# A change to a kernel

A Trainium2 kernel in raw Bass. Each change is traced through the code before it is run; then its result is given, and at the end why.

## The inputs

From the reference program:

~~~python
kernel_name = 'mk_cond_resid_d4_seqx_r4_d2e8c6'
~~~

The reference program's inputs, by name, type and shape:

~~~text
x: float32 [64, 64, 1024]
itok_B_0_15: int32 [64]
itok_B_0_2: int32 [64]
itok_B_0_7: int32 [64]
L0_cond_weights: float32 [16, 64, 64]
L1_cond_W: float32 [1024, 1024]
L1_cond_lora_A: float32 [5, 1024, 32]
L1_cond_lora_B_w: float32 [1024, 32]
L2_cond_weight: float32 [16, 1024, 1024]
L3_cond_W: float32 [1024, 1024]
L3_cond_Wr: float32 [8, 1024]
L3_cond_A: float32 [8, 16, 1024]
L3_cond_B: float32 [8, 1024, 16]
~~~

## The kernel

This version passes the check below. Parts that the changes do not touch are left out, as marked.

~~~python
from contextlib import ExitStack
import concourse.bass as bass
from concourse import mybir
ALU = mybir.AluOpType
ACT = mybir.ActivationFunctionType
F32 = mybir.dt.float32
F32R = mybir.dt.float32r
F16 = mybir.dt.float16
BF16 = mybir.dt.bfloat16
I32 = mybir.dt.int32
U32 = mybir.dt.uint32
X = mybir.AxisListType.X
ABSMAX = bass.bass_isa.ReduceOp.absmax
P = 128
EXPONENT = 0x7F800000
HI, LO = 0, 1
# ... lines 17 to 21 left out
WCHUNK = 2048
def cond_stack_kernel(nc, x, ids, W0, W1, A1, B1, W2, W3, A3, B3, shape_consts, out):
    B, C, D = x.shape
    NT = B * C // P
    K = D // P
# ... lines 27 to 32 left out
    NA = W2.shape[0]
    WN = K * D
    BANK = 512
    HALVES = D // BANK
    assert 2 * C == P and NT * 2 == B and B >= 4 * NA
    with ExitStack() as ctx:
# ... lines 39 to 42 left out
        def sem(name):
            return ctx.enter_context(nc.semaphore(name))
        w1 = sb("w1", [P, 2, WN], F16)
        w3 = sb("w3", [P, 2, WN], F16)
        w2 = sb("w2", [P, 2 * 2 * WN], F16)
        raw = sb("raw", [P, WN], F32)
        a1 = sb("a1", [P, 2, K * N1], F16)
        a3 = sb("a3", [P, 2, K * N3], F16)
        b1 = sb("b1", [3 * R1, D], F32R)
# ... lines 52 to 55 left out
        parts = sb("parts", [P, 2, D], F16)
        xT = [sb(f"x{n}T", [P, 2, K, P], F16) for n in (1, 2, 3)]
        identh = sb("identh", [P, P], F16)
        consts = sb("consts", [P, P + B + 1], F32)
        ident, iotar, iotac = consts[:, 0:P], consts[0:B, P:P + B], consts[0:B, P + B:P + B + 1]
        iotae = consts[:, P:P + NE]
        ones = sb("ones", [1, P], F32)
# ... lines 63 to 69 left out
        W1_, A1_, W3_, A3_, SLOT = 0, 1, 2, 3, 4
        FROM_A1, FROM_A3, FROM_W1 = 4, 5, 6
        partmax = sb("partmax", [P, 10], F32)
        wmax = sb("wmax", [P, 2], F32)
        wall = sb("wall", [P, 1], F32)
        wrow = sb("wrow", [1, 1], F32)
        onecol = sb("onecol", [P, 1], F32)
        waited = sb("waited", [P, 1], F32)
# ... lines 78 to 88 left out
        lowT = sb("lowT", [3 * R1, P], F32R)
# ... lines 90 to 101 left out
        def in_parts(rows, cols, dt=F32):
# ... lines 103 to 111 left out
        before = in_parts(B, B)
# ... lines 113 to 127 left out
        VARIANT, N_1, N_2, R_1, R_2, AD_1, AD_2, SL_1, SL_2, NCTL = range(10)
        ctlf = raw[0:1, 0:NCTL * (NT + 1)].rearrange("p (n t) -> p n t", n=NCTL)
        ctl = sb("ctl", [1, NCTL, NT + 1], I32)
# ... lines 131 to 137 left out
        a1raw = over_w3_f32[:, 0:K * N1]
        a3raw = over_w3_f32[:, WCHUNK:WCHUNK + K * N3]
        w1raw = w2[:, 2 * WN:4 * WN].bitcast(F32)
        b1raw = xT[1][0:3 * R1].rearrange("p a k n -> p (a k n)").bitcast(F32)
        b3raw = xT[2][:, :, :, :].rearrange("p a k n -> p (a k n)").bitcast(F32)
        psY = ps("psY", [P, D], F32)
        psZ = ps("psZ", [P, D], F32)
# ... lines 145 to 152 stand in the diff
        same_ready, counted, order_ready, ordered = (
            sem(n) for n in ("same_ready", "counted", "order_ready", "ordered"))
# ... lines 155 to 157 left out
        w1_loaded = [sem(f"w1_loaded{c}") for c in range(WN // WCHUNK)]
        raw_loaded = [sem(f"raw_loaded{c}") for c in range(WN // WCHUNK)]
# ... lines 160 to 166 left out
        route_chain = sem("route_chain")
        wmax_ready = sem("wmax_ready")
# ... lines 169 to 174 stand in the diff
        b1_ready, b3_ready = sem("b1_ready"), sem("b3_ready")
        whi_ready = sem("whi_ready")
        wlo_ready = sem("wlo_ready")
# ... lines 178 to 180 left out
        l0_done, l1_done, l2_done, l3_done = (sem(f"l{n}_done") for n in range(4))
# ... lines 182 to 185 left out
        lo_ready = [sem(f"lo{n}_ready") for n in (1, 2, 3)]
        hi_ready = [sem(f"hi{n}_ready") for n in (1, 2, 3)]
        xT_done = [sem(f"x{n}T_done") for n in (1, 2, 3)]
        xT_ready = [sem(f"x{n}T_ready") for n in (1, 2, 3)]
        low_masked, low_ready, lowT_copied = sem("low_masked"), sem("low_ready"), sem("lowT_copied")
        top_ready, exp_ready, hg_ready, hgT_copied = (
            sem(n) for n in ("top_ready", "exp_ready", "hg_ready", "hgT_copied"))
# ... lines 193 to 201 left out
        NCHUNK = WN // WCHUNK
        AT_A1, AT_W1, AT_E, AT_A3, AT_W3 = range(5)
        BY_TENSOR = 5
        UNITS = NCHUNK
        def at_adapter(prior):
            return prior + BY_TENSOR - 1
        def split_before(prior):
            return prior * NCHUNK + NCHUNK
        def new_adapter(engine, u, which):
            flag, r, sl = ((N_1, R_1, SL_1), (N_2, R_2, SL_2))[which]
            return (engine.value_load(ctl[0:1, flag, bass.ds(u, 1)], min_val=0, max_val=1),
                    engine.value_load(ctl[0:1, r, bass.ds(u, 1)], min_val=0, max_val=NT),
                    engine.value_load(ctl[0:1, sl, bass.ds(u, 1)], min_val=0, max_val=1))
        def has_second(engine, u):
            return engine.value_load(ctl[0:1, N_2, bass.ds(u, 1)], min_val=0, max_val=1)
        def is_last(u):
            return isinstance(u, int) and u == NT - 1
        def x3_of(u):
            return xin if is_last(u) else x3
# ... lines 221 to 227 stand in the diff
        def raw_chunks(before):
            return [(semaphore, before * 16 + 16) for semaphore in raw_loaded]
        SMALL_CHUNKS = 2
        ROW_AT, CAST_AT = 2 * P, 3 * P
        block = ctx.enter_context(nc.Block())
        @block.sync
        def _(sp):
            def load_x(u, batch_of):
                if not (isinstance(u, int) and u == 0):
                    sp.wait_ge(x_ready[0], u)
                for h in range(2):
                    b = batch_of(h)
                    rows = slice(h * C, h * C + C)
                    sp.dma_start(xin[rows, :], x[bass.ds(b, 1)].rearrange("b c d -> (b c) d")
                                 ).then_inc(x_loaded, 16)
            def load_w0(u, adapter_of):
                for h in range(2):
                    rows = slice(h * C, h * C + C)
                    sp.dma_start(w0[rows, rows], W0[bass.ds(adapter_of(h), 1)].rearrange("a c d -> (a c) d")
                                 ).then_inc(w0_loaded, 16)
# ... lines 248 to 265 stand in the diff
                    cols = slice(c * WCHUNK, c * WCHUNK + WCHUNK)
                    sp.dma_start(raw[:, cols], W2[bass.ds(a, 1)].rearrange("a p n -> (a p) n")[:, cols]
                                 ).then_inc(raw_loaded[c], 16)
            def load_w3():
                for c in range(NCHUNK):
                    cols = slice(c * WCHUNK, c * WCHUNK + WCHUNK)
                    sp.wait_ge(whi_ready, c + 1)
                    sp.wait_ge(wlo_ready, c + 1)
                    sp.dma_start(w1raw[:, cols], W3[:, cols]).then_inc(w1_loaded[c], 16)
            def store(u):
                sp.wait_ge(out_ready, u + 1)
# ... lines 277 to 280 left out
            for n in range(3):
                sp.dma_start(idcol[:, n:n + 1], ids[n].rearrange("(b o) -> b o", o=1)).then_inc(ids_loaded, 16)
            sp.dma_start(idrow[:, :], ids[0].partition_broadcast(B)).then_inc(ids_loaded, 16)
            sp.dma_start(consts[:, :], shape_consts).then_inc(ids_loaded, 16)
            sp.dma_start(a1raw, A1.rearrange("p k n -> p (k n)")).then_inc(a_loaded[0], 16)
            def load_w1(c):
                cols = slice(c * WCHUNK, c * WCHUNK + WCHUNK)
                sp.dma_start(w1raw[:, cols], W1[:, cols]).then_inc(w1_loaded[c], 16)
            load_w1(0)
            load_w1(1)
            sp.wait_ge(batch_ready, 2)
# ... lines 292 to 294 left out
            for i in range(3):
                sp.dma_start(b1raw[i * R1:i * R1 + R1, :], B1).then_inc(b1_loaded, 16)
            sp.wait_ge(ctl_ready, 1)
            load_first_adapter()
            tile_loads(1)
            sp.dma_start(a3raw, A3.rearrange("p k n -> p (k n)")).then_inc(a_loaded[1], 16)
# ... lines 301 to 314 stand in the diff
        @block.gpsimd
        def _(pool):
            def over_partitions(c):
                pool.wait_ge(wmax_ready, c + 1)
                nc.gpsimd.tensor_tensor(wmax[:, 1:2], wmax[:, 0:1], onecol[:, :], ALU.mult)
                pool.drain()
# ... lines 321 to 335 stand in the diff
                for c in chunks:
                    at, m = c * WCHUNK, min(n, c * WCHUNK + WCHUNK)
                    nc.scalar.activation(dst(at, m), src[:, at:m], ACT.Copy, scale=scale_ap).then_inc(done, 1)
            def bound_chunk(c, src, n, loaded, over, column, adds=1):
                at, m = c * WCHUNK, min(n, c * WCHUNK + WCHUNK)
# ... lines 341 to 347 stand in the diff
                        act.wait_ge(wscale_ready, i)
                    else:
                        act.wait_ge(partmax_ready, i * UNITS + c)
                    bound_chunk(c, raw, WN, raw_chunks(prior)[c], over, c)
                act.drain()
            def high_chunks(slot, chunks):
                high_parts(chunks, raw, lambda c, m: w2[:, bass.ds(slot * (2 * WN) + c, m - c)], WN,
                           wscale[:, bass.ds(slot + SLOT, 1)], whi_ready)
            def high_adapter(prior, slot, chunks):
                act.wait_ge(wscale_ready, at_adapter(prior) + 1)
                high_chunks(slot, chunks)
# ... lines 359 to 361 left out
            def high_part(n, u):
                act.wait_ge(scale_ready[n], u + 1)
                if not (isinstance(u, int) and u == 0 and n == 0):
                    act.wait_ge(*parts_before(n, u))
                nc.scalar.activation(parts[:, HI, :], (x1, x2, x3_of(u))[n], ACT.Copy, scale=scale[:, n:n + 1]
                                     ).then_inc(hi_ready[n], 1)
            def row_bound(n, u):
                act.wait_ge(x_ready[n], u + 1)
                over = xT_of(n, u)[:, HI].rearrange("p k n -> p (k n)").bitcast(BF16)
                nc.scalar.activation(over, (x1, x2, x3_of(u))[n], ACT.Abs, scale=2.0 ** -MEAN,
                                     accum_out=rowmax[:, n:n + 1]).then_inc(bound_ready[n], 1)
            def parts_before(n, u):
                before, v = {0: (1, u - 1), 1: (2, u - 1), 2: (0, u + 1)}[n]
                if n == 1 and isinstance(u, int) and u == 0:
                    before, v = 0, 0
                if is_last(u) and n == 2:
                    before, v = 1, u
                return (xT_done[before], v + 1) if on_tensor(before, v) else (xT_ready[before], v * 16 + 16)
            def copy_transposed(n, u):
                act.wait_ge(xT_done[n], u + 1)
                nc.scalar.copy(xT_of(n, u)[:, HI], psT[:, HI])
                nc.scalar.copy(xT_of(n, u)[:, LO], psT[:, LO]).then_inc(xT_ready[n], 16)
# ... lines 384 to 395 stand in the diff
            def copy_hgT(u):
                act.wait_ge(hgT_done, u + 1)
                nc.scalar.copy(hgT[:, :, :], psU[:, 0:2 * P].rearrange("p (a n) -> p a n", a=2)).then_inc(hgT_copied, 1)
# ... lines 399 to 408 stand in the diff
                act.wait_ge(wscale_ready, AT_W1 + 1)
                high_parts(chunks, w1raw, lambda c, m: w1[:, HI, c:m], WN, wscale[:, W1_:W1_ + 1], whi_ready)
            def high_w3(chunks):
                act.wait_ge(wscale_ready, AT_W3 + 1)
                high_parts(chunks, w1raw, lambda c, m: w3[:, HI, c:m], WN, wscale[:, W3_:W3_ + 1], fixed_hi)
# ... lines 414 to 438 left out
            act.drain().then_inc(tile_whi, 2)
            bound_chunk(0, a3raw, K * N3, (a_loaded[1], 16), over_w3(4), FROM_A3, UNITS)
            act.wait_ge(wscale_ready, AT_A3)
            act.wait_ge(partmax_ready, AT_W3 * UNITS)
# ... lines 443 to 445 left out
            high_small(AT_A3, a3raw, a3, K * N3, A3_)
            act.wait_ge(fixed_lo, 2)
            high_w3([0])
            high_part(2, 0)
            high_w3([1])
            copy_transposed(2, 0)
# ... lines 452 to 502 stand in the diff
        def _(dve):
            def scale_from(maxima, e, f, chain, base):
# ... lines 505 to 510 left out
            def weight_max(i, column, pieces=NCHUNK):
                dve.wait_ge(partmax_ready, i * UNITS + UNITS)
                nc.vector.tensor_reduce(wmax[:, 0:1], partmax[:, column:column + pieces], X, ALU.max).then_inc(wmax_ready, 1)
            def weight_scale_of(i, maxima, col):
                base = i * WLINKS
                scale_from(maxima, wexpo[:, :], wflip[:, :], wprep_chain, base)
                at = bass.ds(col, 1)
                nc.vector.tensor_scalar(winv[:, at], wexpo[:, :], 2.0 ** TOP / SCALE_MAX, 2.0 ** -TOP,
                                        ALU.max, ALU.mult).then_inc(wprep_chain, 1)
                nc.vector.tensor_scalar(winvtop[:, at], wexpo[:, :], 2.0 ** TOP / SCALE_MAX, 2.0 ** (-TOP - XTOP),
                                        ALU.max, ALU.mult).then_inc(wprep_chain, 1)
                nc.vector.tensor_scalar(wscale[:, at], wflip[:, :], 2.0 ** (TOP - 1), SCALE_MAX,
                                        ALU.mult, ALU.min).then_inc(wscale_ready, 1)
            def weight_scale_by_tensor(i, col, column=0, pieces=NCHUNK):
                weight_max(i, column, pieces)
                dve.wait_ge(wrow_done, i + 1)
# ... lines 527 to 533 stand in the diff
                dve.wait_ge(wprep_chain, i * WLINKS + WLINKS)
                dve.wait_ge(wscale_ready, i + 1)
                for j in chunks:
                    c, m = j * WCHUNK, min(n, j * WCHUNK + WCHUNK)
# ... lines 538 to 540 left out
            def split_adapter(i, prior, slot, chunks):
                low_parts(i, raw, lambda c, m: w2[:, bass.ds(slot * (2 * WN) + c, m - c)],
                          lambda c, m: w2[:, bass.ds(slot * (2 * WN) + (WN + c), m - c)], WN,
# ... lines 544 to 554 stand in the diff
            def split_rows(n, u):
                split_scale(n, u)
                split_low(n, u)
            def rows_of(n, u):
                return (x1, x2, x3_of(u))[n]
            def row_bound(n, u):
                dve.wait_ge(x_ready[n], u + 1)
                nc.vector.tensor_reduce(rowmax[:, n:n + 1], rows_of(n, u), X, ALU.max, apply_absolute_value=True
                                        ).then_inc(bound_ready[n], 1)
            def row_scale(n, u):
                base = u * ROWLINKS
                dve.wait_ge(bound_ready[n], u + 1)
                e, f = expo[:, n:n + 1], flip[:, n:n + 1]
                scale_from(rowmax[:, n:n + 1], e, f, scale_chain[n], base)
                nc.vector.tensor_scalar(scale[:, n:n + 1], f, 2.0 ** (XTOP - 1), SCALE_MAX,
                                        ALU.mult, ALU.min).then_inc(scale_ready[n], 1)
            def split_scale(n, u):
                row_bound(n, u)
                row_scale(n, u)
            def row_unscale(n, u):
# ... lines 575 to 586 left out
            def split_low(n, u):
                src = rows_of(n, u)
                if n != 1 and not (isinstance(u, int) and u == 0):
                    row_unscale(n, u)
                if n == 2:
                    nc.vector.tensor_scalar(inv3[:, :], expo[:, n:n + 1], 2.0 ** XTOP / SCALE_MAX,
                                            winvtop[:, A3_:A3_ + 1], ALU.max, ALU.mult).then_inc(inv3_ready, 1)
                dve.wait_ge(hi_ready[n], u + 1)
                dve.wait_ge(scale_ready[n], u + 1)
                nc.vector.scalar_tensor_tensor(out=parts[:, LO, :], in0=src, scalar=scale[:, n:n + 1],
                                               in1=parts[:, HI, :], op0=ALU.mult, op1=ALU.subtract
                                               ).then_inc(lo_ready[n], 1)
            def add_x1(u):
                dve.wait_ge(l0_done, u + 1)
                nc.vector.tensor_tensor(x1, psZ[:, :], xin, ALU.add).then_inc(x_ready[0], 1)
            def make_x2(u):
                add_x2(u)
                split_rows(1, u)
            def add_x2(u):
                dve.wait_ge(l1_done, u + 1)
# ... lines 607 to 612 left out
            def add_x3(u, first):
                dve.wait_ge(l2_done, u + 1)
                dve.wait_ge(unscale_ready[1], u + 1)
                if not (first or is_last(u)):
                    dve.wait_ge(stored, u * 32)
                nc.vector.scalar_tensor_tensor(out=x3_of(u), in0=psZ[:, :], scalar=unscale[:, 1:2], in1=x2,
                                               op0=ALU.mult, op1=ALU.add).then_inc(x_ready[2], 1)
            def make_out(u):
                dve.wait_ge(l3_done, u + 1)
                dve.wait_ge(unscale_ready[2], u + 1)
                nc.vector.scalar_tensor_tensor(out=x3_of(u), in0=psY[:, :], scalar=unscale_of(2, u), in1=x3_of(u),
                                               op0=ALU.mult, op1=ALU.add).then_inc(out_ready, 1)
            def make_low(u):
# ... lines 626 to 631 left out
                nc.vector.tensor_reduce(low[:, :], lowm[:, :, :], X, ALU.add).then_inc(low_chain, 1)
# ... lines 633 to 639 left out
            def make_gates(u):
                choose_experts(u)
                weigh_experts(u)
                gate_rows(u)
            def choose_experts(u):
# ... lines 645 to 653 left out
                dve.drain()
# ... lines 655 to 678 left out
            def gate_rows(u):
# ... lines 680 to 684 left out
                dve.wait_ge(hg_chain, u * 2 + 1)
                nc.vector.tensor_copy(hgp[:, HI, :], hg[:, :]).then_inc(hg_chain, 1)
# ... lines 687 to 728 stand in the diff
                links[0] += 1
                dve.wait_ge(route_chain, links[0])
            nc.vector.memset(ones[:, :], 1.0)
# ... lines 732 to 761 left out
            nc.vector.tensor_scalar(diag[:, :], ident[0:B, 0:B], keycol[:, 0:1], None, ALU.mult).then_inc(order_ready, 1)
# ... lines 763 to 795 left out
            nc.vector.tensor_copy(ctl[:, :, :], ctlf[:, :, :]).then_inc(ctl_ready, 1)
# ... lines 797 to 819 left out
            def copy_low_transposed(n, u):
                dve.wait_ge(xT_done[n], u + 1)
                nc.vector.tensor_copy(xT[n][:, LO], psT[:, LO]).then_inc(xT_ready[n], 8)
# ... lines 823 to 845 left out
            dve.drain().then_inc(tile_wlo, 2)
# ... lines 847 to 851 left out
            fixed_low(AT_A3, a3raw, K * N3, a3, A3_, fixed_hi, 1, fixed_lo)
            add_x3(0, True)
            split_scale(2, 0)
            low_w3([0])
            split_low(2, 0)
            dve.wait_ge(wprep_chain, AT_W3 * WLINKS + WLINKS)
            row_unscale(2, 0)
# ... lines 859 to 879 stand in the diff
                pe.wait_ge(x_loaded, (u + 1) * 32)
                pe.wait_ge(w0_loaded, (u + 1) * 32)
                if tiles_before == 1:
                    pe.wait_ge(x_ready[0], 1)
                elif tiles_before == 2:
                    pe.wait_ge(x_ready[2], u - 1)
                for n in range(HALVES):
                    cols = slice(n * BANK, n * BANK + BANK)
                    last = nc.tensor.matmul(psZ[:, cols], w0[:, :], xin[:, cols], start=True, stop=True)
                last.then_inc(l0_done, 1)
# ... lines 890 to 894 left out
            def over_partitions(i):
                pe.wait_ge(wmax_ready, i + 1)
                nc.tensor.transpose(psU[0:1, ROW_AT:ROW_AT + P], wmax[:, 0:1], ident).then_inc(wrow_done, 1)
                pe.wait_ge(wrowmax_ready, i + 1)
                nc.tensor.matmul(psU[:, CAST_AT:CAST_AT + 1], ones[:, :], wrow[:, :], start=True, stop=True
                                 ).then_inc(wcast_done, 1)
            def transposes(n, u):
                pe.wait_ge(hi_ready[n], u + 1)
                pe.wait_ge(lo_ready[n], u + 1)
                if (n, u) != (0, 0):
                    pe.wait_ge(*copied_before(n, u))
                for part in (HI, LO):
                    for k in range(K):
                        last = nc.tensor.transpose(psT[:, part, k, :], parts[:, part, k * P:k * P + P], identh[:, :])
                last.then_inc(xT_done[n], 1)
            def projection(xt, w, n, done):
                for k in range(K):
                    for i, (xp, wp) in enumerate(PASSES):
                        last = nc.tensor.matmul(psS[:, 0:n], xt[:, xp, k, :], w[:, wp, k * n:k * n + n],
                                                start=(k == 0 and i == 0), stop=(k == K - 1 and i == 2))
                last.then_inc(done, 1)
            def product(xt, w, n, blocks):
                for k in blocks:
                    for i, (xp, wp) in enumerate(PASSES):
                        nc.tensor.matmul(psY[:, n * BANK:n * BANK + BANK], xt[:, xp, k, :],
                                         w[:, wp, k * D + n * BANK:k * D + n * BANK + BANK],
                                         start=(k == 0 and i == 0), stop=False)
# ... lines 922 to 928 stand in the diff
                                            start=False, stop=(i == len(terms) - 1))
                if n == HALVES - 1:
                    last.then_inc(done, 1)
            def low_transpose(t):
# ... lines 933 to 942 stand in the diff
                    pe.wait_ge(hg_ready, t - 1)
# ... lines 944 to 957 stand in the diff
                    pe.wait_ge(low_ready, v + 2)
                projection(xT_of(2, v), a3, N3, la3_done)
            def gated_transposes(v, x2_next=True):
# ... lines 961 to 963 left out
                for part in (HI, LO):
                    last = nc.tensor.transpose(psU[:, part * P:part * P + P], hgp[:, part, :].bitcast(F32), ident)
                last.then_inc(hgT_done, 1)
            def low_rank3(v, n):
                pe.wait_ge(hgT_copied, v + 1)
                low_rank(n, [(hgT[:, xp, :], b3[:, wp, :]) for xp, wp in PASSES], l3_done)
            def layer3(v, first):
# ... lines 971 to 976 left out
                for c in range(NCHUNK):
                    if first:
# ... lines 979 to 987 stand in the diff
                    low_rank3(v, n)
# ... lines 989 to 998 stand in the diff
                                if v < 2:
                                    last = nc.tensor.matmul(psZ[:, cols], xT[1][:, xp, k, :], weights2(v, wp, k, n),
                                                            start=start, stop=stop)
                                else:
                                    for h, slot in enumerate((v - 2, 3 - v)):
                                        rows = slice(h * C, h * C + C)
                                        last = nc.tensor.matmul(psZ[rows, cols], xT[1][:, xp, k, rows],
                                                                weights2(slot, wp, k, n), start=start, stop=stop)
                        if n == HALVES - 1:
                            last.then_inc(l2_done, 1)
            def layer2_first():
                pe.wait_ge(xT_ready[1], 16)
                pe.wait_ge(x_ready[0], 2)
                for c in range(NCHUNK):
                    pe.wait_ge(whi_ready, NCHUNK + c + 1)
                    pe.wait_ge(wlo_ready, NCHUNK + c + 1)
                    for n in range(HALVES):
                        for k in blocks_of(c):
                            for i, (xp, wp) in enumerate(PASSES):
                                last = nc.tensor.matmul(psZ[:, n * BANK:n * BANK + BANK], xT[1][:, xp, k, :],
                                                        weights2(0, wp, k, n),
                                                        start=(k == 0 and i == 0), stop=(k == K - 1 and i == 2))
                last.then_inc(l2_done, 1)
            def variant_of(t):
                return pe.value_load(ctl[0:1, VARIANT, bass.ds(t, 1)], min_val=0, max_val=3)
            def layer2(t, variant, x1_next):
                pe.wait_ge(xT_ready[1], t * 16 + 16)
                pe.wait_ge(tile_whi, t + 1)
# ... lines 1027 to 1034 stand in the diff
            nc.tensor.matmul(psS[0:B, B:2 * B], allones[:, :], diag[:, :], start=True, stop=True).then_inc(ordered, 1)
            pe.wait_ge(keys_ready, 1)
            for n in range(4):
                last = nc.tensor.matmul(psS[0:1, (n + 2) * B:(n + 3) * B], vals[:, n:n + 1], perm1h[:, :],
                                        start=True, stop=True)
            last.then_inc(sorted_done, 1)
            pe.wait_ge(ctl_ready, 1)
            for n, row in enumerate((srt[:, 2, :], srt[:, 3, :], parity[:, :])):
                for h in range(2):
                    last = nc.tensor.matmul(psU[h * C:h * C + C, n * NT:n * NT + NT], ones[:, 0:C],
                                            row.rearrange("p (t h) -> p h t", h=2)[:, h, :], start=True, stop=True)
            last.then_inc(tok_done, 1)
# ... lines 1047 to 1052 left out
            pe.wait_ge(xT_ready[0], 16)
            projection(xT[0], a1, N1, la1_done)
            for c in range(NCHUNK):
                pe.wait_ge(whi_ready, c + 1)
                pe.wait_ge(wlo_ready, c + 1)
                for n in range(HALVES):
# ... lines 1059 to 1065 stand in the diff
            layer2_first()
            over_partitions(AT_A3)
            over_partitions(AT_W3)
            transposes(0, 1)
            variant = variant_of(1)
# ... lines 1071 to 1073 left out
            with pe.Fori(2, NT - 1) as t:
                variant = variant_of(t)
# ... lines 1076 to 1078 left out
            last_t = NT - 1
            variant = variant_of(last_t)
            layer1(last_t, 2)
            projection3(last_t - 1)
            pe.wait_ge(x_ready[1], last_t + 1)
            product(xT[2], w3, 0, range(K))
            gated_transposes(last_t - 1)
            layer2(last_t, variant, False)
            product(xT[2], w3, 1, range(K))
            transposes(2, last_t)
            for n in range(HALVES):
                low_rank3(last_t - 1, n)
# ... lines 1091 to 1099 stand in the diff
    import concourse.bacc as _bacc
    import numpy as _np
# ... lines 1102 to 1104 left out
    b, c, d = x.shape
# ... lines 1106 to 1110 left out
    nl, _, r1 = inputs["L1_cond_lora_A"].shape
    ne, r3, _ = inputs["L3_cond_A"].shape
# ... lines 1113 to 1143 left out
~~~

## The check

Each version is built for the chip and then run in the instruction-level simulator with its race detector on. The run must end, and the outputs must be finite and agree with the reference within bounds. A version can fail by a data race, a semaphore race, a deadlock, NaN or inf, wrong values, a read of memory that it has not written, or a refusal by the build. The simulator fills memory that was never written with NaN and refuses most reads of bytes that still belong to an earlier tile.

## Change 1, to the kernel above

~~~diff
--- before.py
+++ after.py
@@ -145,8 +145,7 @@
         psT = ps("psT", [P, 2, K, P], F16)
         psS = ps("psS", [P, BANK], F32)
         psU = ps("psU", [P, BANK], F32)
-        over_x1T, over_x2T, over_x3T = (
-            xT[n][:, :, :, :].rearrange("p a k n -> p (a k n)").bitcast(BF16) for n in range(3))
+        over_x1T, over_x3T = (xT[n][:, :, :, :].rearrange("p a k n -> p (a k n)").bitcast(BF16) for n in (0, 2))
         def over_w3(place):
             return w3[:, :, :].rearrange("p a n -> p (a n)")[:, place * WCHUNK:place * WCHUNK + WCHUNK].bitcast(BF16)
         ids_loaded = sem("ids_loaded")
@@ -169,6 +168,9 @@
         wall_ready = sem("wall_ready")
         wrow_done, wrowmax_ready, wcast_done = sem("wrow_done"), sem("wrowmax_ready"), sem("wcast_done")
         wscale_ready = sem("wscale_ready")
+        tmax_ready, trow_done, trowmax_ready, tcast_done = (
+            sem(n) for n in ("tmax_ready", "trow_done", "trowmax_ready", "tcast_done"))
+        transpose_due = sem("transpose_due")
         partmax_ready = sem("partmax_ready")
         fixed_hi, fixed_lo = sem("fixed_hi"), sem("fixed_lo")
         b_chain = sem("b_chain")
@@ -221,7 +223,7 @@
         def xT_of(n, u):
             return xT[0] if n == 2 and is_last(u) else xT[n]
         def on_tensor(n, u):
-            return n == 2 or isinstance(u, int) and (u == 0 or n == 0 and u == 1)
+            return isinstance(u, int) and (u == 0 or n == 0 and u == 1 or n == 2 and is_last(u))
         def unscale_of(n, u):
             column = 3 if n == 2 and is_last(u) else n
             return unscale[:, column:column + 1]
@@ -248,18 +250,12 @@
             def tile_loads(u):
                 load_x(u, lambda h: sp.value_load(batch[0:1, bass.ds(2 * u + h, 1)], min_val=0, max_val=B - 1))
                 load_w0(u, lambda h: sp.value_load(w0id[0:1, bass.ds(2 * u + h, 1)], min_val=0, max_val=W2.shape[0] - 1))
-            def load_adapter(u, which):
-                flag, r, ad = ((N_1, R_1, AD_1), (N_2, R_2, AD_2))[which]
-                n = sp.value_load(ctl[0:1, flag, bass.ds(u, 1)], min_val=0, max_val=1)
-                prior = sp.value_load(ctl[0:1, r, bass.ds(u, 1)], min_val=0, max_val=W2.shape[0] - 1)
-                a = sp.value_load(ctl[0:1, ad, bass.ds(u, 1)], min_val=0, max_val=W2.shape[0] - 1)
-                with sp.If(n > 0):
-                    for c in range(NCHUNK):
-                        cols = slice(c * WCHUNK, c * WCHUNK + WCHUNK)
-                        sp.wait_ge(whi_ready, split_before(prior) - NCHUNK + c + 1)
-                        sp.wait_ge(wlo_ready, split_before(prior) - NCHUNK + c + 1)
-                        sp.dma_start(raw[:, cols], W2[bass.ds(a, 1)].rearrange("a p n -> (a p) n")[:, cols]
-                                     ).then_inc(raw_loaded[c], 16)
+            def transpose_parts(n, u):
+                sp.wait_ge(hi_ready[n], u + 1)
+                sp.wait_ge(lo_ready[n], u + 1)
+                sp.sem_inc(transpose_due, 1)
+                sp.dma_start(xT_of(n, u)[:, :, :, :].rearrange("p a k n -> p (a k) n"),
+                             parts[:, :, :].rearrange("p a n -> p (a n)"), transpose=True).then_inc(xT_ready[n], 16)
             def load_first_adapter():
                 a = sp.value_load(ctl[0:1, AD_1, 0:1], min_val=0, max_val=W2.shape[0] - 1)
                 for c in range(NCHUNK):
@@ -301,14 +297,17 @@
             load_w3()
             sp.dma_start(b3raw, B3).then_inc(b3_loaded, 16)
             tile_loads(2)
-            load_adapter(2, 0)
+            transpose_parts(1, 1)
+            transpose_parts(0, 2)
             store(0)
             with sp.Fori(2, NT - 1) as t:
                 tile_loads(t + 1)
-                load_adapter(t, 1)
-                load_adapter(t + 1, 0)
+                transpose_parts(2, t - 1)
+                transpose_parts(1, t)
+                transpose_parts(0, t + 1)
                 store(t - 1)
-            load_adapter(NT - 1, 1)
+            transpose_parts(2, NT - 2)
+            transpose_parts(1, NT - 1)
             store(NT - 2)
             store(NT - 1)
             sp.wait_ge(stored, 32 * NT)
@@ -321,15 +320,11 @@
                 nc.gpsimd.partition_all_reduce(wall[:, 0:1], wmax[:, 1:2], P, ABSMAX).then_inc(wall_ready, 1)
             nc.gpsimd.memset(onecol[:, :], 1.0).then_inc(onecol_ready, 1)
             pool.drain()
-            def second_adapter(u):
-                with pool.If(has_second(pool, u) > 0):
-                    over_partitions(at_adapter(new_adapter(pool, u, 1)[1]))
             pool.wait_ge(ctl_ready, 1)
             with pool.Fori(2, NT) as t:
-                n, prior, _ = new_adapter(pool, t, 0)
-                with pool.If(n > 0):
+                second, prior, _ = new_adapter(pool, t, 1)
+                with pool.If(second > 0):
                     over_partitions(at_adapter(prior))
-                second_adapter(t)
         @block.scalar
         def _(act):
             def high_parts(chunks, src, dst, n, scale_ap, done):
@@ -341,7 +336,7 @@
                 act.wait_ge(*loaded)
                 nc.scalar.activation(over[:, 0:m - at], src[:, at:m], ACT.Abs, accum_out=partmax[:, column:column + 1]
                                      ).then_inc(partmax_ready, adds)
-            def bound_adapter(prior, over, chunks=range(NCHUNK)):
+            def bound_adapter(prior, over, chunks):
                 i = at_adapter(prior)
                 for c in chunks:
                     if c == 0:
@@ -384,12 +379,15 @@
             def copy_high_transposed(n, u):
                 act.wait_ge(xT_done[n], u + 1)
                 nc.scalar.copy(xT[n][:, HI], psT[:, HI]).then_inc(xT_ready[n], 8)
-            def transpose_parts(n, u):
-                act.wait_ge(lo_ready[n], u + 1)
-                nc.scalar.copy(waited[:, :], onecol[:, :])
-                act.drain()
-                act.dma_start(xT_of(n, u)[:, :, :, :].rearrange("p a k n -> p (a k) n"),
-                              parts[:, :, :].rearrange("p a n -> p (a n)"), transpose=True).then_inc(xT_ready[n], 16)
+            def load_adapter(prior, a):
+                for c in range(NCHUNK):
+                    cols = slice(c * WCHUNK, c * WCHUNK + WCHUNK)
+                    act.wait_ge(whi_ready, split_before(prior) - NCHUNK + c + 1)
+                    act.wait_ge(wlo_ready, split_before(prior) - NCHUNK + c + 1)
+                    act.dma_start(raw[:, cols], W2[bass.ds(a, 1)].rearrange("a p n -> (a p) n")[:, cols]
+                                  ).then_inc(raw_loaded[c], 16)
+            def adapter_id(u, which):
+                return act.value_load(ctl[0:1, (AD_1, AD_2)[which], bass.ds(u, 1)], min_val=0, max_val=NA - 1)
             def copy_lowT(u):
                 act.wait_ge(lowT_done, u + 1)
                 nc.scalar.copy(lowT[:, :], psU[0:3 * R1, 0:P]).then_inc(lowT_copied, 1)
@@ -399,10 +397,11 @@
             def gate_exp(u):
                 act.wait_ge(top_ready, u + 1)
                 nc.scalar.activation(g[:, 0:1], top8[:, 1:2], ACT.Exp, bias=nmax[:, 0:1]).then_inc(exp_ready, 1)
-            def second_adapter(u, second, over=over_x1T):
-                with act.If(second > 0):
+            def second_adapter(u):
+                with act.If(has_second(act, u) > 0):
                     n, prior, slot = new_adapter(act, u, 1)
-                    bound_adapter(prior, over)
+                    load_adapter(prior, adapter_id(u, 1))
+                    bound_adapter(prior, over_x3T, range(NCHUNK))
                     high_adapter(prior, slot, range(NCHUNK))
                 act.drain().then_inc(tile_whi, 1)
             def high_w1(chunks):
@@ -452,51 +451,46 @@
             high_w3([2])
             copy_lowT(1)
             high_w3([3])
-            high_part(1, 1)
-            gate_exp(0)
-            transpose_parts(1, 1)
-            copy_hgT(0)
-            high_part(0, 2)
-            transpose_parts(0, 2)
             act.wait_ge(fixed_lo, SMALL_CHUNKS + NCHUNK)
-            def tile_end(t, n, prior, slot):
+            def next_adapter(t):
+                n, prior, slot = new_adapter(act, t + 1, 0)
+                a = adapter_id(t + 1, 0)
                 with act.If(n > 0):
-                    act.wait_ge(l3_done, t)
-                    bound_adapter(prior, over_x3T)
-                row_bound(2, t)
-                high_part(2, t)
-                with act.If(n > 0):
-                    high_adapter(prior, slot, [0, 1])
-                copy_transposed(2, t)
-                copy_lowT(t + 1)
-                with act.If(n > 0):
-                    high_adapter(prior, slot, [2])
-            n, prior, slot = new_adapter(act, 2, 0)
-            tile_end(1, n, prior, slot)
-            def tile_step(t, last):
-                n, prior, slot = new_adapter(act, t, 0)
-                second = has_second(act, t)
+                    load_adapter(prior, a)
+                return n, prior, slot
+            def x2_parts(t):
                 row_bound(1, t)
                 gate_exp(t - 1)
                 high_part(1, t)
+            def tile_step(t, n, prior, slot):
+                x2_parts(t)
                 with act.If(n > 0):
-                    high_adapter(prior, slot, [3])
-                transpose_parts(1, t)
-                second_adapter(t, second)
+                    bound_adapter(prior, over_x1T, [0, 1])
                 copy_hgT(t - 1)
-                if last:
-                    row_bound(2, t)
-                    high_part(2, t)
-                    copy_transposed(2, t)
-                    return
-                n, prior, slot = new_adapter(act, t + 1, 0)
                 row_bound(0, t + 1)
+                with act.If(n > 0):
+                    act.drain()
+                    bound_adapter(prior, over_x1T, [2])
                 high_part(0, t + 1)
-                transpose_parts(0, t + 1)
-                tile_end(t, n, prior, slot)
+                with act.If(n > 0):
+                    act.wait_ge(l3_done, t)
+                    bound_adapter(prior, over_x3T, [3])
+                    high_adapter(prior, slot, [0, 1])
+                row_bound(2, t)
+                high_part(2, t)
+                copy_lowT(t + 1)
+                with act.If(n > 0):
+                    high_chunks(slot, [2, 3])
+            tile_step(1, *next_adapter(1))
             with act.Fori(2, NT - 1) as t:
-                tile_step(t, False)
-            tile_step(NT - 1, True)
+                second_adapter(t)
+                tile_step(t, *next_adapter(t))
+            second_adapter(NT - 1)
+            x2_parts(NT - 1)
+            copy_hgT(NT - 2)
+            row_bound(2, NT - 1)
+            high_part(2, NT - 1)
+            copy_transposed(2, NT - 1)
             gate_exp(NT - 1)
             copy_hgT(NT - 1)
         @block.vector
@@ -527,7 +521,20 @@
                 nc.vector.tensor_reduce(wrow[:, :], psU[0:1, ROW_AT:ROW_AT + P], X, ALU.max).then_inc(wrowmax_ready, 1)
                 dve.wait_ge(wcast_done, i + 1)
                 weight_scale_of(i, psU[:, CAST_AT:CAST_AT + 1], col)
-            def weight_scale_end(prior, slot):
+            def next_scale(t, n, prior, slot):
+                with dve.If(n > 0):
+                    dve.wait_ge(partmax_ready, at_adapter(prior) * UNITS + UNITS)
+                nc.vector.tensor_reduce(wmax[:, 0:1], partmax[:, 0:NCHUNK], X, ALU.max).then_inc(tmax_ready, 1)
+                dve.wait_ge(trow_done, t)
+                nc.vector.tensor_reduce(wrow[:, :], psU[0:1, ROW_AT:ROW_AT + P], X, ALU.max).then_inc(trowmax_ready, 1)
+                dve.wait_ge(tcast_done, t)
+                with dve.If(n > 0):
+                    dve.sem_inc(wmax_ready, 1)
+                    dve.sem_inc(wall_ready, 1)
+                    weight_scale_of(at_adapter(prior), psU[:, CAST_AT:CAST_AT + 1], slot + SLOT)
+                    adapter_low(prior, slot, [0])
+            def second_scale(prior, slot):
+                weight_max(at_adapter(prior), 0)
                 dve.wait_ge(wall_ready, prior)
                 weight_scale_of(at_adapter(prior), wall[:, 0:1], slot + SLOT)
             def low_parts(i, src, hi, lo, n, scale_ap, hi_done, hi_base, lo_done, chunks):
@@ -544,11 +551,10 @@
                           wscale[:, bass.ds(slot + SLOT, 1)], whi_ready, split_before(prior), wlo_ready, chunks)
             def adapter_low(prior, slot, chunks):
                 split_adapter(at_adapter(prior), prior, slot, chunks)
-            def second_adapter(u, second):
-                with dve.If(second > 0):
+            def second_adapter(u):
+                with dve.If(has_second(dve, u) > 0):
                     n, prior, slot = new_adapter(dve, u, 1)
-                    weight_max(at_adapter(prior), 0)
-                    weight_scale_end(prior, slot)
+                    second_scale(prior, slot)
                     adapter_low(prior, slot, range(NCHUNK))
                 dve.drain().then_inc(tile_wlo, 1)
             ROWLINKS, UNSCALELINKS = 2, 2
@@ -687,42 +693,29 @@
                 dve.wait_ge(hg_chain, u * 2 + 2)
                 nc.vector.tensor_tensor(hgp[:, LO, :], hg[:, :], hgp[:, HI, :].bitcast(F32), ALU.subtract
                                         ).then_inc(hg_ready, 1)
-            def tile_step(t, last):
-                n, prior, slot = new_adapter(dve, t, 0)
-                second = has_second(dve, t)
+            def x2_and_gates(t):
                 add_x2(t)
                 choose_experts(t - 1)
                 row_scale(1, t)
                 weigh_experts(t - 1)
                 split_low(1, t)
                 gate_rows(t - 1)
-                with dve.If(n > 0):
-                    adapter_low(prior, slot, range(NCHUNK // 2, NCHUNK))
-                second_adapter(t, second)
-                if last:
-                    row_unscale(1, t)
-                    add_x3(t, False)
-                    row_scale(2, t)
-                    split_low(2, t)
-                    make_out(t - 1)
-                    return
+            def tile_step(t):
+                x2_and_gates(t)
                 add_x1(t + 1)
+                n, prior, slot = new_adapter(dve, t + 1, 0)
                 row_unscale(1, t)
                 row_scale(0, t + 1)
                 split_low(0, t + 1)
                 make_out(t - 1)
-                tile_end(t)
-            def tile_end(t):
-                n, prior, slot = new_adapter(dve, t + 1, 0)
-                with dve.If(n > 0):
-                    weight_max(at_adapter(prior), 0)
+                next_scale(t, n, prior, slot)
                 add_x3(t, False)
                 make_low(t + 1)
                 row_scale(2, t)
                 split_low(2, t)
                 with dve.If(n > 0):
-                    weight_scale_end(prior, slot)
-                    adapter_low(prior, slot, range(NCHUNK // 2))
+                    adapter_low(prior, slot, range(1, NCHUNK))
+                second_adapter(t + 1)
             links = [0]
             def link(ins):
                 ins.then_inc(route_chain, 1)
@@ -859,21 +852,20 @@
             low_w3([1])
             make_low(1)
             low_w3([2, 3])
-            make_x2(1)
             link(nc.vector.tensor_scalar(c3[:, :], wscale[:, W3_:W3_ + 1], winv[:, A3_:A3_ + 1], 2.0,
                                          ALU.mult, ALU.mult))
-            make_gates(0)
-            add_x1(2)
-            split_scale(0, 2)
-            split_low(0, 2)
-            make_out(0)
-            row_unscale(1, 1)
-            tile_end(1)
+            tile_step(1)
             with dve.Fori(2, NT - 1) as t:
-                tile_step(t, False)
-            tile_step(NT - 1, True)
-            make_gates(NT - 1)
-            make_out(NT - 1)
+                tile_step(t)
+            last = NT - 1
+            x2_and_gates(last)
+            row_unscale(1, last)
+            add_x3(last, False)
+            row_scale(2, last)
+            split_low(2, last)
+            make_out(last - 1)
+            make_gates(last)
+            make_out(last)
         @block.tensor
         def _(pe):
             def layer0(u, tiles_before):
@@ -922,7 +914,7 @@
             CHUNK_BLOCKS = WCHUNK // D
             def blocks_of(c):
                 return range(c * CHUNK_BLOCKS, c * CHUNK_BLOCKS + CHUNK_BLOCKS)
-            BEFORE, AFTER = range(K - 2), range(K - 2, K)
+            FIRST, SECOND = range(K // 2), range(K // 2, K)
             def low_rank(n, terms, done):
                 for i, (lhsT, b) in enumerate(terms):
                     last = nc.tensor.matmul(psY[:, n * BANK:n * BANK + BANK], lhsT, b[:, n * BANK:n * BANK + BANK],
@@ -933,10 +925,9 @@
                 pe.wait_ge(low_ready, t + 1)
                 nc.tensor.transpose(psU[0:3 * R1, 0:P], lowp[:, :, :].rearrange("p a r -> p (a r)").bitcast(F32), ident
                                     ).then_inc(lowT_done, 1)
-            def low_rank1(t):
+            def low_rank1(t, n):
                 pe.wait_ge(lowT_copied, t + 1)
-                for n in range(HALVES):
-                    low_rank(n, [(lowT[:, :], b1)], l1_done)
+                low_rank(n, [(lowT[:, :], b1)], l1_done)
             def layer1(t, tiles_before):
                 pe.wait_ge(xT_ready[0], t * 16 + 16)
                 if tiles_before == 2:
@@ -944,14 +935,16 @@
                 projection(xT[0], a1, N1, la1_done)
                 if tiles_before == 2:
                     pe.wait_ge(out_ready, t - 1)
-                product(xT[0], w1, 0, range(K))
-                transposes(2, t - 1)
-                product(xT[0], w1, 1, BEFORE)
+                product(xT[0], w1, 0, FIRST)
                 if tiles_before == 2:
                     pe.wait_ge(hgT_copied, t - 1)
                 low_transpose(t)
-                product(xT[0], w1, 1, AFTER)
-                low_rank1(t)
+                product(xT[0], w1, 0, SECOND)
+                low_rank1(t, 0)
+                if tiles_before == 1:
+                    transposes(2, 0)
+                product(xT[0], w1, 1, range(K))
+                low_rank1(t, 1)
             def projection3(v, x2_next=True):
                 pe.wait_ge(xT_ready[2], v * 16 + 16)
                 if x2_next:
@@ -979,9 +972,9 @@
                         pe.wait_ge(fixed_hi, SMALL_CHUNKS + c + 1)
                         pe.wait_ge(fixed_lo, SMALL_CHUNKS + c + 1)
                     product(xT[2], w3, 0, blocks_of(c))
-                product(xT[2], w3, 1, BEFORE)
+                product(xT[2], w3, 1, range(0, 2))
                 gated_transposes(v)
-                product(xT[2], w3, 1, AFTER)
+                product(xT[2], w3, 1, range(2, K))
                 if first:
                     pe.wait_ge(b3_ready, 1)
                 for n in range(HALVES):
@@ -989,10 +982,19 @@
             def weights2(slot, part, k, n):
                 at = (slot * 2 + part) * WN + k * D + n * BANK
                 return w2[:, at:at + BANK]
-            def layer2_half(variant, n):
+            def next_row(t):
+                pe.wait_ge(tmax_ready, t)
+                nc.tensor.transpose(psU[0:1, ROW_AT:ROW_AT + P], wmax[:, 0:1], ident).then_inc(trow_done, 1)
+            def next_cast(t):
+                pe.wait_ge(trowmax_ready, t)
+                nc.tensor.matmul(psU[:, CAST_AT:CAST_AT + 1], ones[:, :], wrow[:, :], start=True, stop=True
+                                 ).then_inc(tcast_done, 1)
+            def layer2_half(t, variant, n, adapter_next):
                 for v in range(4):
                     with pe.If(variant == v):
                         for k in range(K):
+                            if n == 1 and k == 2 and adapter_next:
+                                next_cast(t)
                             for i, (xp, wp) in enumerate(PASSES):
                                 start, stop = k == 0 and i == 0, k == K - 1 and i == 2
                                 cols = slice(n * BANK, n * BANK + BANK)
@@ -1027,8 +1029,10 @@
                 pe.wait_ge(tile_wlo, t + 1)
                 if x1_next:
                     pe.wait_ge(x_ready[0], t + 2)
-                layer2_half(variant, 0)
-                layer2_half(variant, 1)
+                layer2_half(t, variant, 0, x1_next)
+                if x1_next:
+                    next_row(t)
+                layer2_half(t, variant, 1, x1_next)
             pe.wait_ge(same_ready, 1)
             nc.tensor.matmul(psS[0:B, 0:B], allones[:, :], same[:, :], start=True, stop=True).then_inc(counted, 1)
             pe.wait_ge(order_ready, 1)
@@ -1059,7 +1063,8 @@
                     product(xT[0], w1, n, blocks_of(c))
             low_transpose(0)
             pe.wait_ge(b1_ready, 1)
-            low_rank1(0)
+            for n in range(HALVES):
+                low_rank1(0, n)
             layer0(1, 1)
             over_partitions(AT_E)
             transposes(1, 0)
@@ -1091,9 +1096,9 @@
             projection3(last_t, False)
             pe.wait_ge(out_ready, last_t)
             product(xT_of(2, last_t), w3, 0, range(K))
-            product(xT_of(2, last_t), w3, 1, BEFORE)
+            product(xT_of(2, last_t), w3, 1, FIRST)
             gated_transposes(last_t, False)
-            product(xT_of(2, last_t), w3, 1, AFTER)
+            product(xT_of(2, last_t), w3, 1, SECOND)
             for n in range(HALVES):
                 low_rank3(last_t, n)
 def kernel(**inputs):
~~~

### Trace

1. Hunks in order.
- Views: `over_x2T` goes; `over_x1T` and `over_x3T` remain over xT[0] and xT[2].
- Semaphores: tmax_ready, trow_done, trowmax_ready, tcast_done and transpose_due are new.
- `on_tensor`: (2,u) is now a PE transpose only for u=0 and the last tile.
- SP: `load_adapter` leaves; `transpose_parts` arrives (parts to xT by DMA, for n=2, 1, 0).
- Pool: only second adapters use the all-reduce (wmax, wall).
- ACT: takes adapter loads into raw. `second_adapter(u)` now uses `over_x3T` and heads the loop body. First-adapter work on xT[0], xT[2] and w2 is spread through `tile_step`.
- DVE: `next_scale` (wmax, wrow, psU), `second_scale`, and a reordered `tile_step` with `second_adapter(t + 1)` last.
- PE: layer1 is split differently. `next_row` and `next_cast` write psU at columns 256 and 384 inside layer2. layer3 and the tail have new block ranges.

2. SP transposes. `sp.wait_ge(hi_ready[n], u + 1)` and the lo_ready wait cover both writers of parts. For u=1, n=1 both thresholds are 2. The copy increments xT_ready[n] by 16, so xT_ready[2] reaches 32 for u=1, which matches `v * 16 + 16`. The dtype is F16, the destination is SBUF and the issuer is SP. All DMA transposes now come from one stream; ACT issues plain copies of raw only, so the Trainium skill's warning about two transposing streams (DMA: Bandwidth & Descriptors) does not apply. transpose_due is incremented and no printed line waits on it, so it blocks nothing.

3. First-adapter bounds on ACT. Does `bound_adapter(prior, over_x1T, [0, 1])` in tile t hit a live xT[0]? It follows `row_bound(1,t)`, which waits x_ready[1] ≥ t+1. That comes from add_x2 after l1_done, so layer1(t) has finished with xT[0]. bound_adapter ends in `act.drain()`, then row_bound(0,t+1) runs, then a drain, then chunk 2, then the drain again, then high_part(0,t+1). SP's DMA into xT[0] waits for hi_ready[0] from that last instruction. This is ordered. Chunk 3 uses xT[2] after `act.wait_ge(l3_done, t)`, so layer3(t-1) has finished with xT[2]. This is ordered too.

4. Second adapter on ACT. For the body with t=3, `second_adapter(3)` runs first: load_adapter, `bound_adapter(prior, over_x3T, range(NCHUNK))`, high_adapter. Who owns xT[2] at that time? The preceding body, t=2, ended with row_bound(2,2), high_part(2,2), copy_lowT(3) and perhaps high_chunks. SP's body t=3 issues `transpose_parts(2, 2)` into xT[2]. PE then reads it in projection3(2) and in layer3(2) through `product(xT[2], w3, ...)`.
   - The last ACT wait on l3_done, if n>0 in body 2, was for the value 2, so it covers layer3(1) only. Layer3(2) would need 3.
   - copy_lowT(3) waits lowT_done ≥ 4, which PE raises in the middle of layer1(3). The printed tail shows `layer1(last_t, 2)` before `projection3(last_t - 1)`, so the reads of xT[2] come later still.

5. Could another wait in second_adapter order it? load_adapter waits whi_ready and wlo_ready for the prior splits. On DVE, split_low(2,2) comes before `adapter_low(prior, slot, range(1, NCHUNK))`, so at best wlo_ready shows that parts is complete. It does not show that SP's DMA has landed or that PE has read. bound_chunk waits raw_loaded. The c=0 branch waits wscale_ready for the earlier adapter, and c>0 waits partmax_ready. None of these is xT_ready[2] or l3_done. The scratch view is 2·8·128 = 2048 BF16 elements if D = 1024 (four chunks of 2048, as `high_w3([3])` implies), so it covers all of xT[2]. The ACT write is therefore unordered against the DMA write and against the reads in projection3(2) of the same bytes. The old line had `over=over_x1T`, after high_part(1,t), where step 3's reasoning made xT[0] free.

6. Does the branch run? It needs N_2=1 for some tile t≥2. Batches are grouped by adapter and taken in pairs, and a second new adapter in one tile needs both halves to start a new adapter. Drawn ids may do this, but it is not certain, since the routing lines are left out.

7. The w2 slots give a separate question. In tile t, `high_adapter(prior, slot, [0, 1])` and `adapter_low(prior, slot, [0])` now come before any wait for x_ready[2] or l2_done of t, so they do not wait for l2_done(t). Their scale follows tcast_done ≥ t, which next_cast raises at n=1, k=2 of layer2(t). Matmuls for k=2..7 of that half still read w2. If tile t is uniform, it reads the slot of the latest adapter, and the new one takes the other slot. If tile t is mixed, `enumerate((v - 2, 3 - v))` reads both slots, and the adapter new at t+1 overwrites the older one. Chunk 0 holds blocks k=0,1, already issued before next_cast; does ACT's chunk 1 (k=2,3) collide? `high_adapter(..., [0, 1])` writes it with no l2_done wait, so it can race with the k=2,3 reads. Here too the needed routing depends on the ids.

8. Second-adapter counters. DVE's sem_inc pair on wmax_ready and wall_ready keeps the totals at one per adapter. Pool waits `wmax_ready, c + 1`, and DVE then waits `wall_ready, prior`. In program order the DVE increments come after any earlier Pool increment it has already waited for. No wait is left short.

9. The row and cast handshake. tmax_ready, trow_done, trowmax_ready and tcast_done each rise once per tile from t=1, matching the waits for t. DVE takes wmax again only after trow_done, and tmax_ready is raised even when n=0. PE writes psU at k==2 of a half that accumulates in psZ, a different tensor. The row write follows low_rank1's wait for lowT_copied. The loop's order of layer3 against layer2 is left out, so a cycle through make_out(t-1) cannot be settled here.

10. layer1 blocks FIRST and SECOND cover range(K) once with start at k=0. `low_rank1(t, 0)` closes bank 0 and low_rank1(t, 1) raises l1_done. `range(0, 2)` plus `range(2, K)` likewise covers K. Arithmetic is intact.

11. Weighing. The strongest fault is the reuse of xT[2] as scratch in second_adapter, with no order against the transpose DMA into it and the reads in projection3. It is met at the first tile t≥2 that has a second adapter. The w2 overlap of step 7 is a second race. With the race detector on, this should be reported before any value is compared. The forecast is a data race; the remaining doubt is whether the ids exercise the branch.

Verdict before the run: it fails with a data race (chance of passing: 10 in 100).

### Result

The version deadlocked.

~~~text
DeadlockException: Deadlock detected!
simulate(): machine quiescent with 15 timeline(s) still parked — deadlock:
  Core 0: ACT waits for PE, PE waits for ACT.
  The program has branches, so an instruction said to be still to come may never run.
  Core 0: ACT is stuck at I-666 (TensorCopy, kernel.py:377): x3T_done (Sem171) is 0 and must be >= 1. PE I-3072 (Matmult, k
~~~

## Trying a fix

ACT's first TensorCopy in copy_transposed(2, 0) needs x3T_done (Sem171) ≥ 1 and reads 0; PE's Matmult line is cut, likely low_rank1(1, 0). Change 1 moved `transposes(2, 0)` behind `low_rank1(t, 0)`, whose lowT_copied ≥ 2 comes from copy_lowT(1), later on ACT. A repair must run the transposes before low_transpose, as before; moving them on PE keeps ACT's order. The same count fails at the end: PE raises xT_done[2] only for tiles 0 and NT - 1, reaching 2, while copy_transposed(2, NT - 1) asks NT. Two hidden races are mended too: step 4's xT[2] scratch goes to xT[1], which layer2(t - 1) has released before row_bound(2, t - 1); step 7's chunk 1 write waits until x_ready[2] has covered layer2(t).

~~~diff
--- before.py
+++ after.py
@@ -146,5 +146,6 @@
         psS = ps("psS", [P, BANK], F32)
         psU = ps("psU", [P, BANK], F32)
-        over_x1T, over_x3T = (xT[n][:, :, :, :].rearrange("p a k n -> p (a k n)").bitcast(BF16) for n in (0, 2))
+        over_x1T, over_x2T, over_x3T = (
+            xT[n][:, :, :, :].rearrange("p a k n -> p (a k n)").bitcast(BF16) for n in range(3))
         def over_w3(place):
             return w3[:, :, :].rearrange("p a n -> p (a n)")[:, place * WCHUNK:place * WCHUNK + WCHUNK].bitcast(BF16)
@@ -374,5 +375,5 @@
                 return (xT_done[before], v + 1) if on_tensor(before, v) else (xT_ready[before], v * 16 + 16)
             def copy_transposed(n, u):
-                act.wait_ge(xT_done[n], u + 1)
+                act.wait_ge(xT_done[n], 2 if n == 2 and is_last(u) else u + 1)
                 nc.scalar.copy(xT_of(n, u)[:, HI], psT[:, HI])
                 nc.scalar.copy(xT_of(n, u)[:, LO], psT[:, LO]).then_inc(xT_ready[n], 16)
@@ -402,5 +403,5 @@
                     n, prior, slot = new_adapter(act, u, 1)
                     load_adapter(prior, adapter_id(u, 1))
-                    bound_adapter(prior, over_x3T, range(NCHUNK))
+                    bound_adapter(prior, over_x2T, range(NCHUNK))
                     high_adapter(prior, slot, range(NCHUNK))
                 act.drain().then_inc(tile_whi, 1)
@@ -476,10 +477,10 @@
                     act.wait_ge(l3_done, t)
                     bound_adapter(prior, over_x3T, [3])
-                    high_adapter(prior, slot, [0, 1])
+                    high_adapter(prior, slot, [0])
                 row_bound(2, t)
                 high_part(2, t)
                 copy_lowT(t + 1)
                 with act.If(n > 0):
-                    high_chunks(slot, [2, 3])
+                    high_chunks(slot, [1, 2, 3])
             tile_step(1, *next_adapter(1))
             with act.Fori(2, NT - 1) as t:
@@ -937,4 +938,6 @@
                     pe.wait_ge(out_ready, t - 1)
                 product(xT[0], w1, 0, FIRST)
+                if tiles_before == 1:
+                    transposes(2, 0)
                 if tiles_before == 2:
                     pe.wait_ge(hgT_copied, t - 1)
@@ -942,6 +945,4 @@
                 product(xT[0], w1, 0, SECOND)
                 low_rank1(t, 0)
-                if tiles_before == 1:
-                    transposes(2, 0)
                 product(xT[0], w1, 1, range(K))
                 low_rank1(t, 1)
~~~

PE raises x3T_done before it needs lowT_copied, so ACT can reach copy_lowT(1); the last copy's threshold 2 equals the two PE transposes. The xT[1] scratch adds no space and is drained before row_bound(1, t). Moving chunk 1 behind copy_lowT keeps the whi_ready counts, and DVE asks for it only after make_low(t + 1). Left-out lines, above all copied_before and the loop body on PE, may still hide a wait or race. A pass is more likely than not. Chance of passing: 72 in 100.

The patched version passed the check.

The run confirms that the hang is gone and the counts balance; the patched version was not run on a chip. The patch cures the fault. "must run the transposes before low_transpose" is too strong: the printed cycle only needs them before `low_rank1(t, 0)`. The scratch, chunk and count hunks were not tested alone, so "Two hidden races" is unproven. Chunk 1's cast gives up its overlap with `layer2(t)`, even in uniform tiles.

## Why change 1 failed

The rule comes from the code: each engine takes its waits in program order, so two engines that each hold back what the other waits for both stop. Here `low_rank1(1, 0)` on PE waits for `lowT_copied` ≥ 2, which `copy_lowT(1)` raises behind `copy_transposed(2, 0)` on ACT, and that copy waits for the `transposes(2, 0)` that PE holds behind `low_rank1(1, 0)`. The message names ACT's wait; PE's line is cut, so its place is read from the printed order. Before the change `transposes(2, t - 1)` preceded both `low_transpose(t)` and `low_rank1(t)`, so the same order on ACT formed no cycle. A chip would hang too. The Trainium skill's page on debugging hangs names unsatisfiable semaphore waits as a usual cause.

The trace in hindsight. Step 10 went wrong. It read the new `layer1` only for block coverage ("Arithmetic is intact") and never set PE's new order beside ACT's printed `copy_transposed(2, 0)` then `copy_lowT(1)`. Step 1's note that layer1 "is split differently" was not followed up.

Step 2 checked only the DMA counts. The shortfall of `xT_done[2]` at the final `copy_transposed(2, NT - 1)` was visible from the new `on_tensor` and the transposes that `layer1` no longer makes for later tiles. No run reached that wait unpatched.

Steps 4 to 6 put a race on `over_x3T` first. The printed lines give no order there, but the run deadlocked in the prologue, before the loop, so it neither shows nor refutes the race. Step 11 is the false step: it forecast that this race would be reported, and a deadlock came first. The same holds for step 7's race on chunk 1, which needs a mixed tile followed by a new first adapter. The patched version changes both places and passed, which does not prove that either branch ran.

To carry over. When a change moves a producing call (here a PE transpose) past a wait on another engine, lay both engines' orders side by side for every trip, the prologue and the tail included where they differ from the loop. When it also removes some producer calls, recount every remaining absolute wait on that semaphore.
